# A change to a kernel

A Trainium2 kernel in raw Bass. Each change is traced through the code before it is run; then its result is given, and at the end why.

## The inputs

From the reference program:

~~~python
kernel_name = 'mk_gnn_ffn_d4_gnn_r32_3b1894'
~~~

The reference program's inputs, by name, type and shape:

~~~text
x: float32 [256, 768]
src: int32 [8192]
dst: int32 [8192]
edge_type_34: int32 [8192]
L0_gnn_W1: float32 [768, 6144]
L0_gnn_a_src1: float32 [8, 768]
L0_gnn_a_dst1: float32 [8, 768]
L0_gnn_b1: float32 [6144]
L0_gnn_W2: float32 [6144, 768]
L0_gnn_a_src2: float32 [1, 768]
L0_gnn_a_dst2: float32 [1, 768]
L0_gnn_b2: float32 [768]
L0_ffn_fc1_w: float32 [96, 768]
L0_ffn_fc1_b: float32 [96]
L0_ffn_fc2_w: float32 [768, 96]
L0_ffn_fc2_b: float32 [768]
L0_ffn_gate_pair: float32 [6, 2, 768]
L0_ffn_atom_in_w: float32 [5, 96, 768]
L0_ffn_atom_in_b: float32 [5, 96]
L0_ffn_atom_out_w: float32 [5, 768, 96]
L0_ffn_atom_out_b: float32 [5, 768]
L0_ffn_balance_bias: float32 [6, 2]
L1_gnn_W1: float32 [768, 6144]
L1_gnn_a_src1: float32 [8, 768]
L1_gnn_a_dst1: float32 [8, 768]
L1_gnn_b1: float32 [6144]
L1_gnn_W2: float32 [6144, 768]
L1_gnn_a_src2: float32 [1, 768]
L1_gnn_a_dst2: float32 [1, 768]
L1_gnn_b2: float32 [768]
L1_ffn_W1: float32 [512, 768]
L1_ffn_b1: float32 [512]
L1_ffn_W2: float32 [768, 512]
L1_ffn_b2: float32 [768]
L1_ffn_Wo: float32 [768, 768]
L1_ffn_bo: float32 [768]
L1_ffn_gamma: float32 [768]
L1_ffn_beta: float32 [768]
L2_gnn_W: float32 [768, 768]
L2_gnn_b: float32 [768]
L2_ffn_router_w: float32 [768, 8]
L2_ffn_router_b: float32 [8]
L2_ffn_w1: float32 [8, 768, 64]
L2_ffn_w2: float32 [8, 768, 64]
L2_ffn_w3: float32 [8, 64, 768]
L3_gnn_W_rel: float32 [34, 768, 768]
L3_gnn_W_root: float32 [768, 768]
L3_gnn_b_rgcn: float32 [768]
L3_gnn_W_gcn: float32 [768, 768]
L3_gnn_b_gcn: float32 [768]
L3_ffn_Wr: float32 [768, 8]
L3_ffn_br: float32 [8]
L3_ffn_W1: float32 [8, 768, 96]
L3_ffn_b1: float32 [8, 96]
L3_ffn_W2: float32 [8, 96, 768]
L3_ffn_b2: float32 [8, 768]
L3_ffn_ln_g: float32 [768]
L3_ffn_ln_b: float32 [768]
~~~

## The kernel

This version passes the check below. Parts that the changes do not touch are left out, as marked.

~~~python
from contextlib import ExitStack, contextmanager
import numpy as np
import concourse.bass as bass
from concourse import mybir
FP32 = mybir.dt.float32
BF16 = mybir.dt.bfloat16
FP32R = mybir.dt.float32r
INT32 = mybir.dt.int32
UINT32 = mybir.dt.uint32
ALU = mybir.AluOpType
ACT = mybir.ActivationFunctionType
AX = mybir.AxisListType
P = 128
N = 256
M = N // P
D = 768
K = D // P
E = 8192
ET = E // P
G = 4
RING = 3
HEADS = 8
# ... lines 23 to 30 left out
NCLS, ATOMS, FH = 6, 5, 96
INNER = 512
# ... lines 33 to 35 left out
CLASS_COLS = ATOMS * FH + 2 * NCLS
class Steps:
    def __init__(self, eng, sem):
        self.eng, self.sem, self.base, self.n = eng, sem, 0, 0
# ... lines 40 to 44 left out
    def loop(self, first, last, each):
        before = self.n
        with self.eng.Fori(first, last) as i:
            self.base, self.n = (i - first) * each + before, 0
            yield i
            assert self.n == each, self.n
        self.base, self.n = 0, before + (last - first) * each
def gnn_ffn_kernel(nc, t):
    ctx = ExitStack()
    with ctx:
        def sb(name, shape, dt=FP32):
            return ctx.enter_context(nc.sbuf_tensor(name, shape, dt))
        def sem(name):
            return ctx.enter_context(nc.semaphore(name))
        w_in = sb("w_in", [P, 2, 3, D])
        w_hi = sb("w_hi", [P, 2, K, D], FP32R)
        w_lo = sb("w_lo", [P, 2, K, D], FP32R)
        x_sb = sb("x_sb", [P, M, D])
        xT_hi = sb("xT_hi", [P, K, N], FP32R)
        xT_lo = sb("xT_lo", [P, K, N], FP32R)
        h_hi = sb("h_hi", [P, M, D], FP32R)
        h_lo = sb("h_lo", [P, M, D], FP32R)
        hid_hi = sb("hid_hi", [P, K, N], FP32R)
        hid_lo = sb("hid_lo", [P, K, N], FP32R)
        z_b = sb("z_b", [P, K, N])
        h_sb = z_b[:, :, :].rearrange("p (m a) n -> p m (a n)", m=M)
        neg_b = sb("neg_b", [P, K, N])
        xn = neg_b[:, :, :].rearrange("p (m a) n -> p m (a n)", m=M)
        b1_head = sb("b1_head", [P, K])
# ... lines 74 to 83 stand in the diff
        ones = sb("ones", [P, P])
        tril = sb("tril", [P, P])
        zero = sb("zero", [P, 512], BF16)
# ... lines 87 to 104 left out
        cnt = sb("cnt", [P, 2, M, N])
# ... lines 106 to 109 left out
        scal = sb("scal", [P, 4])
        scores_b = sb("scores_b", [P, 2, M, N])
# ... lines 112 to 115 left out
        aT_hi = sb("aT_hi", [P, M, N], FP32R)
        aT_lo = sb("aT_lo", [P, M, N], FP32R)
# ... lines 118 to 123 left out
        gp = hbias_bc[0:2 * NCLS, :]
        gnorm = sb("gnorm", [2 * NCLS, 1])
        gdiag = sb("gdiag", [2 * NCLS, 2 * NCLS])
        gsel = sb("gsel", [NCLS, 2, NCLS])
# ... lines 128 to 136 stand in the diff
        rb = sb("rb", [P, 8])
        lg = sb("lg", [P, 16, M, 8])
        outb = spare[:, 0:D].bitcast(BF16).rearrange("p (m n) -> p m n", m=M)
        deg = sb("deg", [P, M])
# ... lines 141 to 159 left out
        bank = [ctx.enter_context(nc.psum_tensor(f"bank{i}", [P, 512], FP32)) for i in range(8)]
# ... lines 161 to 165 left out
        w_high = [sem("w_high_0"), sem("w_high_1")]
        w_low = [sem("w_low_0"), sem("w_low_1")]
# ... lines 168 to 173 stand in the diff
        dve_step, pool_step, act_step = sem("dve_step"), sem("pool_step"), sem("act_step")
        consts = sem("consts")
# ... lines 176 to 180 left out
        e_cntT, e_deg, e_std, e_dinv = sem("e_cntT"), sem("e_deg"), sem("e_std"), sem("e_dinv")
        e_cntT_high, e_cntT_low = sem("e_cntT_high"), sem("e_cntT_low")
        seeded = sem("seeded")
        ln_var, ln_std, ln_xn, ln_t, ln_high, ln_low = [sem("ln_" + s) for s in ("var", "std", "xn", "t", "high", "low")]
        h_mm, h_kept, h_high, h_low = sem("h_mm"), sem("h_kept"), sem("h_high"), sem("h_low")
        scored, src_row, masked, exped, normed = [sem(s) for s in ("scored", "src_row", "masked", "exped", "normed")]
        aT_mm, aT_high, aT_low = sem("aT_mm"), sem("aT_high"), sem("aT_low")
        hid_high, hid_low = sem("hid_high"), sem("hid_low")
        att_mm, z_kept, z_neg, z_exp, elu = sem("att_mm"), sem("z_kept"), sem("z_neg"), sem("z_exp"), sem("elu")
        sum_mm, att2_mm, out_ready = sem("sum_mm"), sem("att2_mm"), sem("out_ready")
# ... lines 191 to 194 left out
        gp_diag, gp_turned, gp_high, gp_low = sem("gp_diag"), sem("gp_turned"), sem("gp_high"), sem("gp_low")
# ... lines 196 to 202 left out
        C_GAT, C_FFN0, C_FFN1, C_GCN2, C_FFN2, C_ROOT, C_REL, C_GCN3, C_FFN3 = (0, 20), 18, 38, 41, 42, 45, 46, 81, 82
        def nth(c):
            return c - 1 if c < C_GAT[1] else c - 3
        NTH_GAT = (0, 18)
        def half_of(c):
            return c % 2
        SHAPES = {C_FFN0: (P, (3, 3), (ATOMS + 1) * FH), C_FFN0 + 1: (FH + 1, (3, 3), D), C_FFN1: (P, (3, 3), INNER),
                  C_FFN1 + 1: (P, (3, 1), D), C_FFN2: (P, (3, 3), INNER), C_FFN2 + 1: (P, (3, 3), INNER),
                  C_FFN2 + 2: (P, (3, 1), D), C_FFN3 + 1: (HID3 + 1, (3, 3), D), C_FFN3 + 2: (HID3 + 1, (1, 1), D)}
        WHOLE = (P, (3, 3), D)
# ... lines 213 to 220 left out
        NODE_BANKS = [[(3, 0, 512, 0), (5, 0, 256, 512)], [(6, 0, 512, 0), (7, 0, 256, 512)]]
        SUM_BANKS = [[(0, 0, 512, 0), (2, 0, 256, 512)], [(1, 0, 512, 0), (2, 256, 512, 512)]]
        TURNED = [((2, 3), (1, 4)), ((0, 1), (4, 2)), ((0, 1), (2, 4)), ((0, 1), (2, 4)), ((2, 4), (6, 7)), ((0, 1), (4, 3)), ((1, 4), (6, 7))]
        PIECES = ((0, 512), (512, D))
# ... lines 225 to 230 left out
        SUMMED = [(0, SUM_BANKS[0][1]), (1, SUM_BANKS[1][1]), (0, SUM_BANKS[0][0]), (1, SUM_BANKS[1][0])]
# ... lines 232 to 301 left out
        def _(pool):
# ... lines 303 to 334 left out
            def add(b, g):
                pool.wait_ge(e_added, b * (16 * G) + (16 * g + 16))
# ... lines 337 to 340 left out
            def batch(b):
                index(b)
                for g in range(G):
                    add(b, g)
            pool.wait_ge(consts, NCONST)
            step(pool.tensor_copy(dump_i[:, :], pcol[:, :]))
            pool.wait_ge(cleared, 16 * 4)
# ... lines 348 to 355 stand in the diff
            n = nth(C_REL + REL)
            for p in range(2):
                pool.wait_ge(w_high[p], n)
                pool.wait_ge(w_low[p], n)
                for k in range(3):
                    pool.indirect_dma_start(
                        out=w_in[:, p, k, :], out_offset=None, in_=t["L3_gnn_W_rel"],
                        in_offset=bass.IndirectOffsetOnAxis(ap=xrow_i[:, 3 * p + k:3 * p + k + 1], axis=0)).then_inc(w_gathered[p], 16)
                if p == 0:
                    pool.wait_ge(e_added, 16 * ET + 16)
# ... lines 366 to 371 left out
        def _(pe):
            def mm(out, lhsT, rhs, start=True, stop=True, **kw):
                return pe.matmul(out, lhsT, rhs, start=start, stop=stop, **kw)
            def mm3(outs, lhsT, start, stop, **kw):
                for a in range(2):
                    for out, rhs in outs:
                        for b in range(2 - a):
                            last = mm(out, lhsT[a], rhs[b], start and a + b == 0, stop and a == 1, **kw)
                return last
            def part(hi, lo, *idx):
                return hi[idx], lo[idx]
# ... lines 383 to 387 left out
            def seed(banks):
                for b in banks:
                    last = mm(bank[b][:, :], zero[:, 0:P], zero[:, :], True, False, skip_group_check=True)
                return last
            def idle(b, n):
                for _ in range(n):
                    mm(bank[b][:, :], zero[:, 0:P], zero[:, :])
# ... lines 395 to 419 left out
            def nodes(m, banks, lhs, rhs, ready=lambda k: None):
                n = len(lhs)
                for k in range(n):
                    ready(k)
                    last = mm3([(bank[b][:, c0:c1], rhs(k, o, o + c1 - c0)) for (b, c0, c1, o) in banks[m]],
                               lhs[k], k == 0, k == n - 1)
                return last
            def node_tile(hi, lo, m, ks):
                return [(hi[:, k, m * P:(m + 1) * P], lo[:, k, m * P:(m + 1) * P]) for k in range(ks)]
            def of_w(half, rows_=P):
                return lambda k, c0, c1: (w_hi[0:rows_, half, k, c0:c1], w_lo[0:rows_, half, k, c0:c1])
            def of_h(sm, c0, c1):
                return h_hi[:, sm, c0:c1], h_lo[:, sm, c0:c1]
            def spread(u):
                pe.wait_ge(scored, u + 1)
                for m in range(M):
                    last = mm(bank[7][:, m * P:(m + 1) * P], scal[:, m:m + 1].to_broadcast([P, P]), ident[:, :])
                last.then_inc(src_row, 1)
            def turn(u):
                pe.wait_ge(normed, u + 1)
                for sm in range(M):
# ... lines 441 to 449 stand in the diff
                    if m == 0 and k % 3 == 0:
                        pe.wait_ge(w_low[k // 3], n + 1)
# ... lines 452 to 470 left out
                def up_second(steps):
                    for m, k in steps:
                        if k == 0:
                            pe.wait_ge(h_high, 9 * layer * 4 + 2 * m + 2)
                        if k == 3:
                            pe.wait_ge(w_low[1], n0 + 3)
# ... lines 477 to 479 left out
                def down(h, n, i0, i1):
                    for i in range(i0, i1):
                        m, k = i // K, i % K
                        if m == 0 and k % 2 == 0:
                            pe.wait_ge(hid_low, (h + HEADS * layer) * 3 + (k // 2 + 1))
                        if m == 0 and k % 3 == 0:
                            pe.wait_ge(w_low[k // 3], n + 1)
                        last = mm3([(bank[b][:, c0_:c1], of_w(0)(k, o, o + c1 - c0_)) for (b, c0_, c1, o) in SUM_BANKS[m]],
                                   part(hid_hi, hid_lo, slice(0, P), k, slice(m * P, (m + 1) * P)), False,
# ... lines 489 to 513 stand in the diff
                            for sm in range(M):
                                last = mm3([(bank[b][:, (k % 2) * N:(k % 2 + 1) * N], part(aT_hi, aT_lo, slice(0, P), sm))],
                                           of_h(sm, k * P, (k + 1) * P), sm == 0, sm == M - 1)
                        last.then_inc(att_mm, 1)
                def rest_of_second():
# ... lines 519 to 523 left out
                    spread(1 + 9 * layer)
# ... lines 525 to 531 stand in the diff
                    spread(h + 9 * layer)
# ... lines 533 to 539 stand in the diff
                else:
                    second = [(m, k) for m in range(M) for k in range(K)]
# ... lines 542 to 548 left out
                turn(9 * layer)
# ... lines 550 to 556 stand in the diff
                attend((0, 1, 2))
                up_second(second[before_sum:])
                pe.wait_ge(z_kept, 3 * HEADS * layer + 3)
                seed((0, 1, 2))
                rest_of_second()
# ... lines 562 to 583 stand in the diff
            turn_tile(0, 1)
            seed((0,) * 12)
            def count_batch(b):
# ... lines 587 to 589 left out
                for g in range(G):
                    for m in range(M):
                        last = mm(bank[m][:, 0:N + REL], all_dst[:, b % RING, g, m * P:(m + 1) * P], all_src[:, b % RING, g, :],
                                  False, False, skip_group_check=True)
                last.then_inc(e_used, 1)
            def count(step_of):
# ... lines 596 to 611 left out
                for m in range(M):
# ... lines 613 to 621 stand in the diff
                    pe.wait_ge(ln_low, 4 + k // 3 + 1)
# ... lines 623 to 811 left out
            nodes(0, NODE_BANKS, hidden(0), w_out, hidden_low).then_inc(w_used, 1)
            for j, mark in enumerate((f_mm[3], w_used)):
                nodes(0, [[(6 + j, 0, HALF, j * HALF)]], hidden(1), w_out).then_inc(mark, 1)
        @block.scalar
        def _(act):
            act.dma_start(bias_bc[:, :], t["L0_gnn_b2"].partition_broadcast(P)).then_inc(ld_bias, 16)
# ... lines 818 to 824 stand in the diff
            def row_bc(out, dram, mark):
                act.dma_start(out, dram.partition_broadcast(P)).then_inc(mark, 16)
            def load_heads(layer, h):
                for j, a in enumerate(("a_src1", "a_dst1")):
                    row_bc(a_bc[:, j, :], t[f"L{layer}_gnn_{a}"][bass.ds(h, 1), :].rearrange("a n -> (a n)"), ld_a)
            def load_key(b):
                act.wait_ge(b_same, b)
# ... lines 832 to 838 stand in the diff
            def high(n, free, half, shape=WHOLE, parts=(0, 1), loaded=None):
                rows_, tiles, cols = shape
                act.wait_ge(w_used, free)
                for p in parts:
                    act.wait_ge(w_full[p], (n if loaded is None else loaded) * 16)
# ... lines 844 to 847 left out
            def high_chunk(c, parts=(0, 1)):
                high(nth(c), used(c - 2), half_of(c), SHAPES.get(c, WHOLE), parts, nth(c) - (1 if c > C_REL + REL else 0))
            deviations = [0]
            def deviation(*tiles):
                for m in tiles:
                    deviations[0] += 1
                    act.wait_ge(ln_var, deviations[0])
                    keep(std[:, m:m + 1], mv[:, m, 1:2], ln_std, ACT.Sqrt, bias=LN_EPS)
            def evict_tile(i, m):
                for half in range(2):
                    act.wait_ge(ln_t, 4 * i + 2 * m + half + 1)
                    keep(turned_half(xT_hi, m, half), turned_bank(i, m, half), ln_high)
            def tile_by_tile(i):
                for m in range(M):
                    deviation(m)
                    evict_tile(i, m)
# ... lines 864 to 866 left out
            def attend(u, ahead):
                act.wait_ge(masked, u + 1)
                for m in range(M):
                    keep(prob[:, m, :], leaky[:, m, :], exped, ACT.Exp, bias=small[:, m:m + 1])
                ahead()
                act.wait_ge(aT_mm, u + 1)
                keep(flat(aT_hi[:, :, :]), bank[7][:, :], aT_high)
            def gat(layer, after):
                c0, n0, b0 = C_GAT[layer], NTH_GAT[layer], layer * HEADS
                def head(h, ahead, first_head=False, second_head=False, last_head=False):
                    u = h + 9 * layer
                    for m in range(0 if layer or not first_head else M, M):
                        if m == 0:
                            act.wait_ge(h_mm, h + (HEADS * layer + 1))
                        else:
                            act.wait_ge(w_used, h * 2 + used(c0))
                        keep_tile(m, h_sb, h_kept)
# ... lines 884 to 889 stand in the diff
                        high(n0 + 3, c0 + 4, 0, parts=(0,))
                    attend(u, ahead)
                    if not first_head:
# ... lines 893 to 898 stand in the diff
                    else:
# ... lines 900 to 929 left out
                    elif not first_head:
# ... lines 931 to 955 stand in the diff
            high(1, 1, 0)
# ... lines 957 to 961 left out
            act.dma_start(key_rows.rearrange("b (g n) -> (b g) n", g=G), key_t[:, :]).then_inc(key_put, 16)
# ... lines 963 to 980 left out
            keep(ramp_sum[:, 1, :], bank[1][:, 0:N], e_kept)
# ... lines 982 to 989 stand in the diff
            act.wait_ge(f_dve[0], 1)
# ... lines 991 to 1000 left out
            act.wait_ge(w_used, used(C_FFN0))
# ... lines 1002 to 1018 left out
            deviation(0)
# ... lines 1020 to 1025 stand in the diff
            row_bc(bias_bc[:, :], t["L2_gnn_b"], ld_bias)
            for c in range(INNER // P):
                act.wait_ge(*((f_mm[1], 1) if c < 2 else (w_used, used(C_FFN1))))
# ... lines 1029 to 1032 left out
            for c in range(K):
                act.wait_ge(*((f_mm[1], 2 + c // 2) if c < 4 else (w_used, used(C_FFN1 + 1))))
# ... lines 1035 to 1141 left out
        def _(dve):
            step = Steps(dve, dve_step)
            add_, mul, mx = ALU.add, ALU.mult, ALU.max
            def tt(out, a, b, op):
                return dve.tensor_tensor(out, a, b, op)
            def ts(out, a, s1, op0, s2=None, op1=None):
                return dve.tensor_scalar(out, a, s1, s2, op0, op1) if op1 is not None else dve.tensor_scalar(out, a, s1, None, op0)
            def dot(out, a, b, acc, op0=mul, op1=add_):
                return dve.tensor_tensor_reduce(out=out, in0=a, in1=b, scale=1.0, scalar=0.0, op0=op0, op1=op1, accum_out=acc)
            def low_of(out, whole, high_, mark):
                tt(out, whole, high_.bitcast(FP32), ALU.subtract).then_inc(mark, 1)
            def low(n, half, shape=WHOLE, parts=(0, 1)):
                rows_, tiles, cols = shape
                for p in parts:
                    dve.wait_ge(w_high[p], n + 1)
                    low_of(w_lo[0:rows_, half, 3 * p:3 * p + tiles[p], 0:cols], w_in[0:rows_, p, 0:tiles[p], 0:cols],
                           w_hi[0:rows_, half, 3 * p:3 * p + tiles[p], 0:cols], w_low[p])
            def low_chunk(c, parts=(0, 1)):
                low(nth(c), half_of(c), SHAPES.get(c, WHOLE), parts)
# ... lines 1161 to 1175 left out
            def scaled(m, before=0):
                dve.wait_ge(ln_std, moments_taken[0] - before)
                step(dve.reciprocal(rstd[:, m:m + 1], std[:, m:m + 1]))
                ts(xn[:, m, :], x_sb[:, m, :], mv[:, m, 0:1], ALU.subtract, rstd[:, m:m + 1], mul).then_inc(ln_xn, 1)
# ... lines 1180 to 1183 left out
                step(ts(xn[:, m, :], x_sb[:, m, :], mv[:, m, 0:1], ALU.subtract, rstd[:, m:m + 1], mul))
            def low_tile(i, m):
# ... lines 1186 to 1191 stand in the diff
                    last = tt(x_sb[:, m, :], x_sb[:, m, :], bias_bc[:, :], add_)
                step(last)
            def boundary(i, stream, bias=None, after_first=lambda: None, before_last=lambda: None, both=False):
# ... lines 1195 to 1205 left out
                    scaled(1)
                before_last()
# ... lines 1208 to 1241 stand in the diff
                step(last)
                if layer == 1:
                    step(ts(small[:, 2:4], small[:, 2:4], 1e-16, add_))
                step(dve.reciprocal(small[:, 4:6], small[:, 2:4]))
# ... lines 1246 to 1254 stand in the diff
                    last = dve.tensor_scalar(same[:, g, :], key_row[:, g, :], key[:, bass.ds(b * G + g, 1)], None, ALU.is_equal)
                last.then_inc(b_same, 1)
                dve.wait_ge(b_same, b + 1)
                dve.wait_ge(b_taken, b + 1)
                for g in range(G):
                    last = dot(same_w[:, g, :], same[:, g, :], tril[:, :], first[:, g:g + 1])
                step(last)
                ts(again[:, :], first[:, :], DUPLICATE, ALU.is_ge).then_inc(b_first, 1)
            def gat(layer):
                c0, n0 = C_GAT[layer], NTH_GAT[layer]
                step(ts(flat(mask[:, :, :]), flat(cnt[:, layer, :, :]), 0.0, ALU.is_equal, NONE, mul))
                def head(h, first_head=False, second_head=False, last_head=False):
                    b = h + HEADS * layer
                    step(dve.tensor_copy(b1_head[:, :], b1c[:, layer, bass.ds(h * K, K)]))
                    if first_head:
                        ahead = second_count if layer == 0 else lambda: None
                    elif second_head:
                        def ahead():
                            pass
                    else:
                        def ahead():
                            low(h * 2 + (n0 + 2), 1, parts=(0,))
                    def first_down():
                        low(n0 + 3, 0, parts=(1,))
                    scores(h + 9 * layer, layer, ahead, begun=first_head and layer == 0,
                           meanwhile=first_down if second_head else lambda: None)
# ... lines 1281 to 1286 stand in the diff
                        low(n0 + 3, 0, parts=(0,))
                    a = (h + HEADS * layer) * 3
                    def negative(j):
                        dve.wait_ge(z_kept, a + (j + 1))
                        ts(flat(neg_b[:, 2 * j:2 * j + 2, :]), flat(z_b[:, 2 * j:2 * j + 2, :]), 0.0, ALU.min).then_inc(z_neg, 1)
                    def unit(j):
                        dve.wait_ge(z_exp, a + (j + 1))
                        dve.scalar_tensor_tensor(flat(neg_b[:, 2 * j:2 * j + 2, :]), flat(neg_b[:, 2 * j:2 * j + 2, :]), -1.0,
                                                 flat(z_b[:, 2 * j:2 * j + 2, :]), add_, mx).then_inc(elu, 1)
                    def remainder(j):
                        dve.wait_ge(hid_high, a + (j + 1))
# ... lines 1298 to 1303 stand in the diff
                        unit(1)
                        remainder(0)
# ... lines 1306 to 1318 stand in the diff
                        low(h * 2 + (n0 + 3), 0)
# ... lines 1320 to 1322 left out
                head(1, second_head=True)
# ... lines 1324 to 1345 stand in the diff
                    last = tt(x_sb[:, m, o:o + c1 - c0], x_sb[:, m, o:o + c1 - c0], bank[b][:, c0:c1], add_)
# ... lines 1347 to 1356 left out
            dve.scalar_tensor_tensor(key[:, :], key[:, :], float(N), edge_f[:, 1, :], mul, add_).then_inc(key_made, 1)
# ... lines 1358 to 1375 left out
            first_out = scores_b[:, :, :, :].rearrange("p a m n -> p (a m n)")[:, 0:D]
# ... lines 1377 to 1387 stand in the diff
            dve.tensor_copy(rdeg[:, 0, :], bank[0][:, N:N + REL]).then_inc(e_mask, 1)
# ... lines 1389 to 1391 left out
            step(tt(ramp_step[:, :, 2:N + 1], ramp_sum[:, :, 1:N], ramp_sum[:, :, 0:N - 1], ALU.subtract))
# ... lines 1393 to 1400 stand in the diff
            step(last)
# ... lines 1402 to 1404 left out
            def own(ap):
                return tt(gsel[:, :, :], ap.rearrange("p (c r) -> p r c", r=2), diag, mul)
# ... lines 1407 to 1420 stand in the diff
            step(ts(gate[:, 12:15], gate[:, 8:11], 1e-12, mx))
# ... lines 1422 to 1428 left out
            tt(gate[:, 22:23], gate[:, 20:21], gate[:, 21:22], ALU.subtract).then_inc(f_dve[0], 1)
            step(tt(gate[:, 30:31], gate[:, 20:21], gate[:, 21:22], ALU.is_ge))
            ts(gate[:, 31:32], gate[:, 30:31], -1.0, mul, 1.0, add_)
            dve.wait_ge(f_act[0], 2 + ATOMS)
# ... lines 1433 to 1483 left out
            for j in range(2):
                dve.wait_ge(f_act[1], 4 * j + 4)
                low_of(hid_lo[:, 2 * j:2 * j + 2, :], z_b[:, 2 * j:2 * j + 2, :], hid_hi[:, 2 * j:2 * j + 2, :], f_dve[1])
# ... lines 1487 to 1492 stand in the diff
            for m in range(M):
# ... lines 1494 to 1766 left out
~~~

## The check

Each version is built for the chip and then run in the instruction-level simulator with its race detector on. The run must end, and the outputs must be finite and agree with the reference within bounds. A version can fail by a data race, a semaphore race, a deadlock, NaN or inf, wrong values, a read of memory that it has not written, or a refusal by the build. The simulator fills memory that was never written with NaN and refuses most reads of bytes that still belong to an earlier tile.

## Change 1, to the kernel above

~~~diff
--- before.py
+++ after.py
@@ -74,10 +74,15 @@
         spare = sb("spare", [P, RING * G * (N + REL) // 2])
         junk = spare[:, 0:D]
         ge = spare[:, 0:M * EXP3 * (HID3 + 1)].rearrange("p (m e h) -> p m e h", m=M, e=EXP3)
+        part_sum = spare[:, 0:M * D].rearrange("p (m n) -> p m n", m=M)
         a_bc = sb("a_bc", [P, 2, D])
+        last_a = sb("last_a", [P, 2, D])
+        last_wa = sb("last_wa", [P, 2 * K])
+        last_sum = sb("last_sum", [P, 2])
         gamma_bc, beta_bc = a_bc[:, 0, :], a_bc[:, 1, :]
         bias_bc = sb("bias_bc", [P, D])
         hbias_bc = sb("hbias_bc", [P, D])
+        last_w = hbias_bc
         b1c = sb("b1c", [P, 2, HEADS * K])
         sbias = sb("sbias", [P, 16])
         ident = sb("ident", [P, P])
@@ -128,9 +133,9 @@
         bb = sb("bb", [NCLS, 2])
         gate = sb("gate", [NCLS, 40])
         wdiag = sb("wdiag", [NCLS, 2, NCLS])
-        atoms = sb("atoms", [NCLS, CLASS_COLS])
+        atoms = spare[0:NCLS, D:D + CLASS_COLS]
         hat = sb("hat", [FH + 1, ATOMS * NCLS])
-        zt = spare[0:FH + 1, D:D + ATOMS * P]
+        zt = scores_b[0:FH + 1, :, :, :].rearrange("p a m n -> p (a m n)")[:, 0:ATOMS * P]
         rw = sb("rw", [P, K * 8])
         rw_hi = sb("rw_hi", [P, K * 8], FP32R)
         rw_lo = sb("rw_lo", [P, K * 8], FP32R)
@@ -168,6 +173,7 @@
         w_used = sem("w_used")
         ld_x, ld_edge, ld_const = sem("ld_x"), sem("ld_edge"), sem("ld_const")
         ld_a, ld_bias = sem("ld_a"), sem("ld_bias")
+        ld_last_a, ld_last_w, last_low = sem("ld_last_a"), sem("ld_last_w"), sem("last_low")
         ld_mid, ld_gate = sem("ld_mid"), sem("ld_gate")
         ld_ct = [sem("ld_ct0"), sem("ld_ct1")]
         zeroed, cleared = sem("zeroed"), sem("cleared")
@@ -348,8 +354,20 @@
             pool.indirect_dma_start(
                 out=cells, out_offset=bass.IndirectOffsetOnAxis(ap=dump_i[:, :], axis=0),
                 in_=zrow[:, 0:1], in_offset=None, compute_op=ALU.add).then_inc(e_added, 16)
-            with step.loop(0, ET // G, 3) as b:
+            def low(c):
+                rows_, tiles, cols = SHAPES[c]
+                for p in range(2):
+                    pool.wait_ge(w_high[p], nth(c) + 1)
+                    pool.tensor_tensor(w_lo[0:rows_, half_of(c), 3 * p:3 * p + tiles[p], 0:cols], w_in[0:rows_, p, 0:tiles[p], 0:cols],
+                                       w_hi[0:rows_, half_of(c), 3 * p:3 * p + tiles[p], 0:cols].bitcast(FP32),
+                                       ALU.subtract).then_inc(w_low[p], 1)
+            with step.loop(0, HEADS - 1, 3) as b:
                 batch(b)
+            low(C_FFN0)
+            with step.loop(HEADS - 1, 2 * HEADS - 1, 3) as b:
+                batch(b)
+            low(C_FFN1)
+            batch(2 * HEADS - 1)
             pool.wait_ge(x_rows, 1)
             pool.tensor_copy(xrow_i[:, :], xrow_f[:, :]).then_inc(x_ready, 1)
             pool.wait_ge(x_ready, 1)
@@ -441,9 +459,9 @@
                     for m in range(M):
                         last = pe.transpose(bank[7][:, sm * N + m * P:sm * N + (m + 1) * P], alpha[:, m, sm * P:(sm + 1) * P], ident[:, :])
                 last.then_inc(aT_mm, 1)
-            def parts_kept(u):
-                pe.wait_ge(aT_low, u + 1)
-                pe.wait_ge(h_low, u * 2 + 2)
+            def parts_kept(layer, h):
+                pe.wait_ge(aT_low, h + 9 * layer + 1)
+                pe.wait_ge(h_low, (h + HEADS * layer) * 2 + 2)
             def gat(layer, between=None):
                 c0, n0, b0 = C_GAT[layer], NTH_GAT[layer], layer * HEADS
                 def step_of(m, banks, k, n, half, first=False):
@@ -489,25 +507,47 @@
                                    False, skip_group_check=True)
                     if i1 == M * K:
                         last.then_inc(w_used, 1)
+                def last_source(k):
+                    if k % 2 == 0:
+                        pe.wait_ge(elu, (HEADS - 1 + HEADS * layer) * 3 + k // 2 + 1)
+                    mm(bank[7][:, 0:N], last_wa[:, 2 * k:2 * k + 1].to_broadcast([P, P]), neg_b[:, k, :], False, False, skip_group_check=True)
+                    for m in range(M):
+                        mm(bank[7][:, N + m:N + m + 1], neg_b[:, k, m * P:(m + 1) * P], last_wa[:, 2 * k + 1:2 * k + 2],
+                           False, k == K - 1, skip_group_check=True)
+                def last_spread():
+                    pe.wait_ge(scored, HEADS + 9 * layer + 1)
+                    for m in range(M):
+                        last = mm(bank[7][:, m * P:(m + 1) * P], scal[:, m:m + 1].to_broadcast([P, P]), ident[:, :],
+                                  False, True, skip_group_check=True)
+                    last.then_inc(src_row, 1)
                 def down_last(h, n):
-                    for _ in range(8):
-                        mm(bank[1][:, :], zero[:, 0:P], zero[:, :], False, False, skip_group_check=True)
+                    seed((7,))
+                    for k in range(4):
+                        last_source(k)
                     weights(n)
-                    for j in range(3):
-                        pe.wait_ge(hid_low, (h + HEADS * layer) * 3 + j + 1)
-                        if j == 1:
-                            continue
-                        for m, (b, c0_, c1, o) in SUMMED:
-                            for k in ((0, 1) if j == 0 else (2, 3, 4, 5)):
-                                last = mm3([(bank[b][:, c0_:c1], of_w(1)(k, o, o + c1 - c0_))],
-                                           part(hid_hi, hid_lo, slice(0, P), k, slice(m * P, (m + 1) * P)), False,
-                                           k == K - 1, skip_group_check=True)
-                            if j == 0:
-                                continue
-                            if b == 1:
-                                last.then_inc(w_used, 2)
-                            elif (b, m) != (2, 0):
-                                last.then_inc(sum_mm, 1)
+                    pe.wait_ge(h_kept, (HEADS + 9 * layer) * 4 + 4)
+                    def piece(i, ks):
+                        m, (b, c0_, c1, o) = SUMMED[i]
+                        for k in ks:
+                            last = mm3([(bank[b][:, c0_:c1], of_w(1)(k, o, o + c1 - c0_))],
+                                       part(hid_hi, hid_lo, slice(0, P), k, slice(m * P, (m + 1) * P)), False,
+                                       k == K - 1, skip_group_check=True)
+                        return last
+                    pe.wait_ge(hid_low, (h + HEADS * layer) * 3 + 1)
+                    piece(0, (0, 1))
+                    piece(1, (0, 1))
+                    for k in (4, 5):
+                        last_source(k)
+                    piece(2, (0, 1))
+                    piece(3, (0, 1))
+                    last_spread()
+                    pe.wait_ge(hid_low, (h + HEADS * layer) * 3 + 3)
+                    piece(0, (2, 3, 4, 5))
+                    piece(1, (2, 3, 4, 5)).then_inc(sum_mm, 1)
+                    piece(2, (2, 3, 4, 5)).then_inc(sum_mm, 1)
+                    piece(3, (2, 3, 4))
+                    turn(HEADS + 9 * layer)
+                    piece(3, (5,)).then_inc(w_used, 2)
                 def attend(banks=(5, 3, 4)):
                     for j, b in enumerate(banks):
                         for k in (2 * j, 2 * j + 1):
@@ -525,7 +565,7 @@
                     first_down(6, 10)
                     turn(1 + 9 * layer)
                     first_down(10, 12)
-                    parts_kept(1 + 9 * layer)
+                    parts_kept(layer, 1)
                     attend()
                 def rest_of(h):
                     down(h - 1, h * 2 + (n0 + 1), 0, 3)
@@ -533,7 +573,7 @@
                     down(h - 1, h * 2 + (n0 + 1), 3, 9)
                     turn(h + 9 * layer)
                     down(h - 1, h * 2 + (n0 + 1), 9, M * K)
-                    parts_kept(h + 9 * layer)
+                    parts_kept(layer, h)
                     attend()
                 if layer == 0:
                     second = [(m, k) for k0 in (0, 3) for m in range(M) for k in range(k0, k0 + 3)]
@@ -550,7 +590,7 @@
                 up_second(second[before_turn:before_sum])
                 if layer == 0:
                     idle(2, 3)
-                parts_kept(9 * layer)
+                parts_kept(layer, 0)
                 if layer == 0:
                     pe.wait_ge(e_mask, 1)
                     pe.wait_ge(e_kept, 2)
@@ -562,22 +602,23 @@
                 with pe.Fori(2, HEADS) as h:
                     up(h, h * 2 + n0)
                     rest_of(h)
-                down_last(HEADS - 1, n0 + 2 * HEADS)
-                idle(4, 4)
-                spread(HEADS + 9 * layer)
                 if layer == 0:
                     pe.wait_ge(ld_gate, 16)
                     for k in range(K):
-                        pe.transpose(bank[4][:, k * 2 * NCLS:(k + 1) * 2 * NCLS], gp[:, k * P:(k + 1) * P], ident[0:2 * NCLS, 0:2 * NCLS])
+                        last = pe.transpose(bank[6][:, k * 2 * NCLS:(k + 1) * 2 * NCLS], gp[:, k * P:(k + 1) * P], ident[0:2 * NCLS, 0:2 * NCLS])
+                    last.then_inc(gp_turned, 1)
+                else:
+                    idle(6, 2)
+                down_last(HEADS - 1, n0 + 2 * HEADS)
+                pe.wait_ge(aT_low, HEADS + 9 * layer + 1)
+                for m in range(M):
+                    if layer == 0 and m == 1:
+                        pe.wait_ge(gp_low, 1)
+                    nodes(m, NODE_BANKS, [part(aT_hi, aT_lo, slice(0, P), sm, slice(m * P, (m + 1) * P)) for sm in range(M)],
+                          of_h, lambda sm: pe.wait_ge(last_low, 4 * layer + 3 + sm)).then_inc(att2_mm, 1)
+                if layer == 0:
                     pe.wait_ge(gp_diag, 1)
-                    mm(bank[4][0:NCLS, K * 2 * NCLS:(K + 1) * 2 * NCLS], ones[0:2 * NCLS, 0:NCLS], gdiag[:, :]).then_inc(gp_turned, 1)
-                idle(3, 18 if layer == 0 else 20)
-                pe.wait_ge(h_high, (HEADS + 9 * layer) * 4 + 4)
-                turn(HEADS + 9 * layer)
-                parts_kept(HEADS + 9 * layer)
-                for m in range(M):
-                    nodes(m, NODE_BANKS, [part(aT_hi, aT_lo, slice(0, P), sm, slice(m * P, (m + 1) * P)) for sm in range(M)],
-                          of_h).then_inc(att2_mm, 1)
+                    mm(bank[4][0:NCLS, 0:2 * NCLS], ones[0:2 * NCLS, 0:NCLS], gdiag[:, :]).then_inc(gp_turned, 1)
             pe.wait_ge(consts, NCONST)
             seed((0,)).then_inc(e_used, RING)
             turn_tile(0, 0)
@@ -613,9 +654,8 @@
                     last = mm(bank[m][:, :], zero[:, 0:P], zero[:, :], False, True, skip_group_check=True)
                 last.then_inc(e_cnt, 1)
             gat(0, count)
-            pe.wait_ge(gp_low, 2)
             turn_tile(1, 0, 4)
-            idle(4, 2)
+            idle(2, 2)
             chunk(C_FFN0)
             for k in range(K):
                 if k % 3 == 0:
@@ -818,7 +858,6 @@
             act.dma_start(b1c[:, 0, :], t["L0_gnn_b1"]).then_inc(ld_const, 16)
             act.dma_start(b1c[:, 1, :], t["L1_gnn_b1"]).then_inc(ld_const, 16)
             act.dma_start(bb[:, :], t["L0_ffn_balance_bias"]).then_inc(ld_const, 16)
-            act.dma_start(gp, t["L0_ffn_gate_pair"].rearrange("c r n -> (c r) n")).then_inc(ld_gate, 16)
             act.dma_start(sbias[0:FH, 0:ATOMS + 1], t["ffn0_bias"]).then_inc(ld_const, 16)
             act.dma_start(sbias[:, 6:10], t["L1_ffn_b1"]).then_inc(ld_const, 16)
             act.dma_start(sbias[:, 10:16], t["L1_ffn_b2"]).then_inc(ld_const, 16)
@@ -832,7 +871,9 @@
                 act.dma_start(flat(key_row[:, :, :]), key_rows[bass.ds(b, 1), :].rearrange("a n -> (a n)").partition_broadcast(P)).then_inc(ld_key, 16)
             def load_last(layer):
                 for j, a in enumerate(("a_src2", "a_dst2")):
-                    row_bc(a_bc[:, j, :], t[f"L{layer}_gnn_{a}"][0, :], ld_a)
+                    row_bc(last_a[:, j, :], t[f"L{layer}_gnn_{a}"][0, :], ld_last_a)
+            def load_last_w(layer, h):
+                act.dma_start(last_w[:, :], t[f"L{layer}_gnn_W2"][bass.ds((HEADS - 1) * D + (h - 1) * P, P), :]).then_inc(ld_last_w, 16)
             def keep(out, ps, mark, func=ACT.Copy, **kw):
                 act.activation(out, ps, func, **kw).then_inc(mark, 1)
             odd_rows = [0, 0]
@@ -884,6 +925,8 @@
                         keep_tile(m, h_hi, h_high)
                     if second_head and layer == 0:
                         high(n0 + 3, c0 + 4, 0, parts=(1,))
+                    if second_head and layer == 1:
+                        load_key(HEADS)
                     if not first_head:
                         high(h * 2 + (n0 + 2), h * 2 + (c0 + 3), 1, parts=(0,))
                     elif layer == 1:
@@ -893,6 +936,11 @@
                         high(h * 2 + (n0 + 2), h * 2 + (c0 + 3), 1, parts=(1,))
                         if second_head:
                             load_key(1 + HEADS * layer)
+                        if last_head:
+                            act.wait_ge(w_used, c0 + 18)
+                            for m in range(M):
+                                for (b, c0_, c1, o) in SUM_BANKS[m]:
+                                    keep(part_sum[:, m, o:o + c1 - c0_], bank[b][:, c0_:c1], h_kept)
                     elif layer == 0:
                         high(n0 + 2, 1, 1, parts=(1,))
                         high(n0 + 3, c0 + 4, 0, parts=(0,))
@@ -931,25 +979,36 @@
                         high(h * 2 + (n0 + 3), h * 2 + (c0 + 4), 0)
                 def tables(h):
                     load_heads(layer, h + 1)
-                    load_key(h + HEADS * layer)
+                    load_last_w(layer, h)
+                    if h is not second:
+                        load_key(h + HEADS * layer)
                 def last_tables():
-                    load_last(layer)
                     load_key(HEADS - 1 + HEADS * layer)
-                head(0, (lambda: load_heads(layer, 1)) if layer == 0 else (lambda: tables(0)), first_head=True)
-                head(1, lambda: load_heads(layer, 2), second_head=True)
+                    if layer == 0:
+                        act.dma_start(gp, t["L0_ffn_gate_pair"].rearrange("c r n -> (c r) n")).then_inc(ld_gate, 16)
+                second = 1
+                head(0, lambda: load_heads(layer, 1), first_head=True)
+                head(1, lambda: tables(second), second_head=True)
                 with act.Fori(2, HEADS - 1) as h:
                     head(h, lambda: tables(h))
                 head(HEADS - 1, last_tables, last_head=True)
-                for i, (m, (b, c0_, c1, o)) in enumerate(SUMMED):
+                def sum_high(i):
+                    m, (b, c0_, c1, o) = SUMMED[i]
                     act.wait_ge(*((w_used, used(c0 + 17)) if b == 1 else (sum_mm, 2 * layer + max(i, 1))))
-                    for out, mark in ((h_sb, h_kept), (h_hi, h_high)):
-                        keep(out[:, m, o:o + c1 - c0_], bank[b][:, c0_:c1], mark)
+                    keep(h_hi[:, m, o:o + c1 - c0_], bank[b][:, c0_:c1], h_high)
+                u = HEADS + 9 * layer
                 if layer == 0:
                     act.wait_ge(gp_turned, 1)
                     keep(w_hi[:, 0, :, FFN0_COLS:FFN0_COLS + 2 * NCLS],
-                         bank[4][:, 0:K * 2 * NCLS].rearrange("p (k c) -> p k c", k=K), gp_high)
-                attend(HEADS + 9 * layer, after)
-                high_chunk(c0 + 19)
+                         bank[6][:, 0:K * 2 * NCLS].rearrange("p (k c) -> p k c", k=K), gp_high)
+                sum_high(0)
+                sum_high(1)
+                def third_and_after():
+                    after()
+                    sum_high(2)
+                attend(u, third_and_after)
+                sum_high(3)
+                high_chunk(c0 + 19, parts=(0,))
             deviation(0, 1)
             evict_tile(0, 0)
             evict_tile(0, 1)
@@ -982,8 +1041,16 @@
             keep(rdeg[:, 1, :], bank[1][:, N:N + REL], e_kept)
             act.wait_ge(key_put, 16)
             act.dma_start(flat(key_row[:, :, :]), key_rows[0, :].partition_broadcast(P)).then_inc(ld_key, 16)
-            gat(0, lambda: load_heads(1, 0))
-            tile_by_tile(1)
+            def next_layer():
+                load_heads(1, 0)
+                load_last(1)
+            load_last(0)
+            gat(0, next_layer)
+            deviation(0)
+            evict_tile(1, 0)
+            deviation(1)
+            high_chunk(C_FFN0 + 1, parts=(1,))
+            evict_tile(1, 1)
             row_bc(bias_bc[:, :], t["L1_gnn_b2"], ld_bias)
             act.wait_ge(e_deg, 1)
             keep(sd[:, :], deg[:, :], e_std, ACT.Sqrt)
@@ -1020,6 +1087,7 @@
             deviation(1)
             evict_tile(3, 0)
             evict_tile(3, 1)
+            high_chunk(C_FFN1 + 1, parts=(1,))
             row_bc(hbias_bc[:, :], t["L1_ffn_bo"], ld_mid)
             row_bc(gamma_bc[:, :], t["L1_ffn_gamma"], ld_mid)
             row_bc(beta_bc[:, :], t["L1_ffn_beta"], ld_mid)
@@ -1186,6 +1254,8 @@
                 for half in range(2):
                     dve.wait_ge(ln_high, 4 * i + 2 * m + half + 1)
                     low_of(turned_half(xT_lo, m, half), turned_bank(i, m, half), turned_half(xT_hi, m, half), ln_low)
+            def biased_tile(m):
+                step(tt(x_sb[:, m, :], x_sb[:, m, :], bias_bc[:, :], add_))
             def biased(bias):
                 dve.wait_ge(ld_bias, 16 * (bias + 1))
                 for m in range(M):
@@ -1208,34 +1278,28 @@
                 low_tile(i, 1)
                 if bias is not None:
                     biased(bias)
-            def tile_kept(u, m, mark, together=False):
-                dve.wait_ge(mark, u * 4 + (m + 3 if together else 2 * m + 2))
-            def tile_dots(u, m, out, together=False):
-                dve.wait_ge(ld_a, u * 32 + 32)
+            def tile_kept(u, m, mark):
+                dve.wait_ge(mark, u * 4 + (2 * m + 2))
+            def tile_dots(u, layer, m, out):
+                dve.wait_ge(ld_a, (u - layer) * 32 + 32)
                 for j in range(2):
-                    tile_kept(u, m, h_kept, together)
+                    tile_kept(u, m, h_kept)
                     last = dot(out, h_sb[:, m, :], a_bc[:, j, :], scal[:, 2 * j + m:2 * j + m + 1])
                     if (j, m) == (0, 1):
                         last.then_inc(scored, 1)
                         dve.wait_ge(scored, u + 1)
                     else:
                         step(last)
-            def tile_low(u, m, together=False):
-                tile_kept(u, m, h_high, together)
+            def tile_low(u, m):
+                tile_kept(u, m, h_high)
                 low_of(h_lo[:, m, :], h_sb[:, m, :], h_hi[:, m, :], h_low)
-            def scores(u, layer, ahead, together=False, begun=False, meanwhile=lambda: None):
-                if not begun:
-                    for m in range(M):
-                        tile_dots(u, m, junk[:, :], together)
-                    tile_low(u, 0, together)
-                meanwhile()
-                dve.wait_ge(src_row, u + 1)
+            def softmax(u, layer, meanwhile):
                 for m in range(M):
                     last = dve.scalar_tensor_tensor(score[:, m, :], bank[7][:, 0:N], scal[:, 2 + m:3 + m], mask[:, m, :], add_, add_)
                 step(last)
                 step(dve.scalar_tensor_tensor(flat(leaky[:, :, :]), flat(score[:, :, :]), 0.2, flat(score[:, :, :]), mul, mx))
                 dve.tensor_reduce(small[:, 0:M], leaky[:, :, :], AX.X, mx, negate=True).then_inc(masked, 1)
-                tile_low(u, 1, together)
+                meanwhile()
                 for m in range(M):
                     dve.wait_ge(exped, u * 2 + m + 1)
                     last = dot(score[:, m, :], prob[:, m, :], cnt[:, layer, m, :], small[:, 2 + m:3 + m])
@@ -1246,9 +1310,49 @@
                 for m in range(M):
                     last = ts(alpha[:, m, :], score[:, m, :], small[:, 4 + m:5 + m], mul)
                 last.then_inc(normed, 1)
-                ahead()
+            def turned_low(u):
                 dve.wait_ge(aT_high, u + 1)
                 low_of(flat(aT_lo[:, :, :]), bank[7][:, :], flat(aT_hi[:, :, :]), aT_low)
+            def scores(u, layer, ahead, begun=False, meanwhile=lambda: None):
+                if not begun:
+                    for m in range(M):
+                        tile_dots(u, layer, m, junk[:, :])
+                    tile_low(u, 0)
+                meanwhile()
+                dve.wait_ge(src_row, u + 1)
+                softmax(u, layer, lambda: tile_low(u, 1))
+                ahead()
+                turned_low(u)
+            def last_scores(layer, ahead):
+                u = HEADS + 9 * layer
+                trash = scores_b[:, :, :, :].rearrange("p a m n -> p (a m n)")[:, 0:D]
+                def sum_low(i):
+                    m, (b, c0, c1, o) = SUMMED[i]
+                    dve.wait_ge(h_high, u * 4 + max(i + 1, 2))
+                    low_of(h_lo[:, m, o:o + c1 - c0], bank[b][:, c0:c1], h_hi[:, m, o:o + c1 - c0], last_low)
+                def first_pieces():
+                    sum_low(0)
+                    sum_low(1)
+                dve.wait_ge(h_kept, u * 4 + 4)
+                for j in range(2):
+                    for m in range(M):
+                        last = dot(trash, part_sum[:, m, :], last_a[:, j, :], scal[:, 2 * j + m:2 * j + m + 1])
+                        if (j, m) == (0, 1):
+                            last.then_inc(scored, 1)
+                            dve.wait_ge(scored, u + 1)
+                        else:
+                            step(last)
+                dve.wait_ge(src_row, u + 1)
+                step(tt(scal[:, 2:4], scal[:, 2:4], bank[7][:, N:N + M], add_))
+                softmax(u, layer, first_pieces)
+                sum_low(2)
+                ahead()
+                turned_low(u)
+                sum_low(3)
+            def last_weights(layer, h, j):
+                if j == 0:
+                    dve.wait_ge(ld_last_w, h * 16 + (HEADS - 2) * 16 * layer)
+                dot(spare[:, j * D:(j + 1) * D], last_w[:, :], last_a[:, j, :], last_sum[:, j:j + 1])
             def batch_firsts(b):
                 dve.wait_ge(ld_key, b * 16 + 16)
                 for g in range(G):
@@ -1281,6 +1385,9 @@
                     if second_head:
                         batch_firsts(b - 1)
                         low(h * 2 + (n0 + 2), 1, parts=(0,))
+                    if last_head:
+                        dve.wait_ge(ld_bias, 16 * (layer + 1))
+                        biased_tile(0)
                     if not first_head or layer == 0:
                         low(h * 2 + (n0 + 2), 1, parts=(1,))
                     if first_head:
@@ -1298,6 +1405,8 @@
                         low_of(hid_lo[:, 2 * j:2 * j + 2, :], neg_b[:, 2 * j:2 * j + 2, :], hid_hi[:, 2 * j:2 * j + 2, :], hid_low)
                     if first_head or last_head:
                         negative(0)
+                        if last_head:
+                            biased_tile(1)
                         negative(1)
                         unit(0)
                         negative(2)
@@ -1306,13 +1415,17 @@
                         unit(2)
                         remainder(1)
                         remainder(2)
-                        if last_head:
-                            batch_firsts(b)
+                        if first_head and layer == 1:
+                            batch_firsts(HEADS - 1)
                     else:
-                        for stage in (negative, unit):
-                            for j in range(3):
-                                stage(j)
+                        for j in range(3):
+                            negative(j)
+                            if j < 2:
+                                last_weights(layer, h, j)
+                        for j in range(3):
+                            unit(j)
                         batch_firsts(b)
+                        dve.tensor_copy(last_wa[:, bass.ds((h - 1) * 2, 2)], last_sum[:, :])
                         for j in range(3):
                             remainder(j)
                     if not first_head and not last_head:
@@ -1324,22 +1437,21 @@
                 with step.loop(2, HEADS - 1, 9 + layer) as h:
                     head(h)
                 head(HEADS - 1, last_head=True)
-                low_chunk(c0 + 18)
-                biased(layer)
+                last_scores(layer, pairs if layer == 0 else lambda: None)
                 if layer == 0:
-                    dve.wait_ge(ld_gate, 16)
                     step(dot(junk[0:2 * NCLS, :], gp, gp, gnorm[:, 0:1]))
                     ts(gdiag[:, :], ident[0:2 * NCLS, 0:2 * NCLS], gnorm[:, 0:1], mul).then_inc(gp_diag, 1)
-                    dve.tensor_reduce(deg[:, :], cnt[:, 0, :, :], AX.X, add_).then_inc(e_deg, 1)
-                scores(HEADS + 9 * layer, layer, pairs if layer == 0 else lambda: None, together=True)
                 def stream(m, parts):
                     dve.wait_ge(att2_mm, 2 * layer + m + 1)
                     return to_stream(m, parts)
                 if layer == 0:
-                    boundary(1, stream, after_first=squares, before_last=lambda: low_chunk(c0 + 19, parts=(0,)))
+                    boundary(1, stream, after_first=squares, before_last=degrees)
                 else:
                     boundary(3, stream, both=True)
                     low_chunk(c0 + 19, parts=(0,))
+            def degrees():
+                low_chunk(C_FFN0 + 1, parts=(0,))
+                dve.tensor_reduce(deg[:, :], cnt[:, 0, :, :], AX.X, add_).then_inc(e_deg, 1)
             def to_stream(m, parts):
                 for j in parts:
                     b, c0, c1, o = NODE_BANKS[m][j]
@@ -1377,11 +1489,11 @@
             for b in range(1, ET // G):
                 hot(b, range(ACT_RAMPS, G))
                 if b == 7:
-                    tile_dots(0, 0, first_out)
+                    tile_dots(0, 0, 0, first_out)
                     tile_low(0, 0)
                 if b == 11:
                     low(2, 1, parts=(0,))
-            tile_dots(0, 1, first_out)
+            tile_dots(0, 0, 1, first_out)
             dve.wait_ge(e_cnt, 1)
             dve.tensor_copy(ramp_sum[:, 0, :], bank[0][:, 0:N])
             dve.memset(ramp_step[:, :, 0:1], 0.0)
@@ -1393,8 +1505,7 @@
             def counted(layer):
                 return tt(cnt[:, layer, :, :], ramp_step[:, :, 1:N + 1], ramp_step[:, :, 0:N], ALU.subtract)
             def second_count():
-                counted(1)
-                step(dve.memset(zt, 0.0))
+                step(counted(1))
             step(counted(0))
             for m in range(M):
                 last = tt(cnt[:, 0, m, m * P:(m + 1) * P], cnt[:, 0, m, m * P:(m + 1) * P], ident[:, :], add_)
@@ -1407,14 +1518,15 @@
             def pairs():
                 new = slice(FFN0_COLS, FFN0_COLS + 2 * NCLS)
                 dve.wait_ge(gp_high, 1)
-                low_of(w_lo[:, 0, :, new], bank[4][:, 0:K * 2 * NCLS].rearrange("p (k c) -> p k c", k=K), w_hi[:, 0, :, new], gp_low)
-                own(bank[4][0:NCLS, K * 2 * NCLS:(K + 1) * 2 * NCLS]).then_inc(gp_low, 1)
-                dve.wait_ge(gp_low, 2)
-                step(dve.tensor_reduce(gate[:, 1:3], gsel[:, :, :], AX.X, add_))
+                low_of(w_lo[:, 0, :, new], bank[6][:, 0:K * 2 * NCLS].rearrange("p (k c) -> p k c", k=K), w_hi[:, 0, :, new], gp_low)
             def squares():
                 dve.wait_ge(ln_xn, 2 * 1 + 1)
+                dve.wait_ge(gp_turned, 2)
+                step(own(bank[4][0:NCLS, 0:2 * NCLS]))
+                step(dve.tensor_reduce(gate[:, 1:3], gsel[:, :, :], AX.X, add_))
                 dot(junk[0:NCLS, :], cls, cls, gate[:, 0:1]).then_inc(f_dve[0], 1)
             gat(0)
+            dve.memset(zt, 0.0)
             step(dve.memset(hrow[FH:FH + 1, :], 1.0))
             dve.wait_ge(ld_const, 16 * 6)
             dve.wait_ge(f_act[0], 1)
@@ -1487,6 +1599,7 @@
             dve.wait_ge(ld_mid, LD_MID[1])
             plus_beta()
             low_chunk(C_FFN1 + 2)
+            batch_firsts(2 * HEADS - 1)
             step(ts(flat(rsel[:, :, :]), flat(rdeg[:, :, :]), EXACT, ALU.is_gt))
             step(ts(flat(rinv[:, :, :]), flat(rdeg[:, :, :]), 1.0, mx))
             step(dve.reciprocal(flat(rinv[:, :, :]), flat(rinv[:, :, :])))
~~~

### Trace

**Step 1. Hunks in order.**
- Buffers: `part_sum` becomes a view of `spare`. `last_a`, `last_wa` and `last_sum` are new. `last_w` aliases `hbias_bc`.
- `atoms` moves into `spare`, and `zt` moves into `scores_b`.
- Semaphores `ld_last_a`, `ld_last_w` and `last_low` are added.
- Pool takes over `low(C_FFN0)` and `low(C_FFN1)`, between batch loops 0..6, 7..14 and batch 15.
- PE: `parts_kept` counts differently. `down_last` is rebuilt around `last_source`, `last_spread` and `piece`. The gate transposes go to bank 6 and the gdiag product to bank 4.
- ACT: `gp` is loaded late. `load_last` targets `last_a`, and `load_last_w` is new. `part_sum` is evicted, `sum_high` is new, and key loads are re-placed.
- DVE: `softmax`, `turned_low`, `last_scores` and `last_weights` appear. Bias is added per tile, and `degrees`, `pairs` and `squares` are rearranged.

**Step 2. Sizes.** REL is 34, so `spare` has 12*290/2 = 1740 columns. `part_sum` needs 1536, and `atoms` ends at 768+492 = 1260. `zt` needs 640 of the 1024 columns of `scores_b`. Net SBUF growth is 6144+48+8-1968, about 4.2 KB. The total cannot be formed.

**Step 3. Two engines on `w_low`.** Could DVE's increment for chunk 19 satisfy PE's wait meant for Pool's chunk 18? `high` waits `w_full[p]` at (n)*16. The one visible loader, Pool's gather, waits `w_high[p], n` and `w_low[p], n` before overwriting `w_in`. If the ordinary loads do the same, Pool's low of chunk 18 precedes load 19, ACT's high 19, and DVE's low 19. Those loads are left out, so no fault can be claimed here.

**Step 4. Key batches.**
- Layer 0: key 0 is preloaded and `load_key(1)` is in head 1. `tables(1)` skips its key because `h is not second` is false. Heads 2..6 load 2..6, and the last head loads 7.
- DVE takes batches 0 and 1 in head 1, and 2..6 in the loop. Batch 7 goes to head 0 of layer 1.
- Layer 1: `load_key(HEADS)` gives 8, then 9, then 10..14, then 15. DVE takes 8 and 9 in head 1, 10..14 in the loop, and 15 after `low_chunk(C_FFN1 + 2)`.
- Pool's 7 + 8 + 1 batches match, so the counts close without a cycle.

**Step 5. DVE steps per looped head.** `b1_head` is 1, the dots 3, score and leaky 2, the sums 1 (+1 in layer 1), the reciprocal 1, and the batch 1. That is 9 + layer, which equals `step.loop(2, HEADS - 1, 9 + layer)`. `last_weights` adds no step.

**Step 6. `h_low`, `h_high`, `h_kept`, `last_low`.** Ordinary heads raise `h_low` by 2 and the last stage raises none, so (h+8*layer)*2+2 is right. The last stage raises `h_kept` by 4 through `part_sum` and `h_high` by 4 through `sum_high`. `last_low` rises in the order m0, m1, m0, m1, so waits at 4*layer+3 and +4 match sm=0 and sm=1.

**Step 7. Banks.** Pieces 0 and 1 share bank 2, and `sum_mm` rises only after piece 1. `sum_low(0)` waits for `h_high` at u*4+2, after ACT has read bank 2 twice. Banks 0 and 1 use +3 and +4. PE waits `h_kept` at +4 before adding to banks evicted into `part_sum`. Bank 6 is protected before the second `nodes` by `pe.wait_ge(gp_low, 1)`. These close.

**Step 8. `last_w` and `last_wa`.** `load_last_w(layer, h)` runs for h=1..6 with rows 7*768+(h-1)*128. DVE waits `ld_last_w` at h*16 + 96*layer: 16 for the first, 96 for h=6, 112 for layer 1's first. Each total is the full count of all loads so far. Reloading is ordered after the previous read because ACT issues it behind `masked` of the next head. `last_wa[:, (h-1)*2..]` covers all six tiles, and PE reads it after `elu` of head 7. The `gp` load likewise follows head 7's `masked`, so it cannot strike a live `last_w` read.

**Step 9. `last_a`.** Who orders its load before its first read? The writer is `row_bc(last_a[:, j, :], ..., ld_last_a)`, called by `load_last(0)` just before `gat(0, next_layer)` and by `load_last(1)` inside `next_layer`. Each call raises `ld_last_a` by 32, giving 32 and then 64.

The readers are `dot(spare[:, j * D:(j + 1) * D], last_w[:, :], last_a[:, j, :], ...)` in `last_weights`, first at head 1, and `dot(trash, part_sum[:, m, :], last_a[:, j, :], ...)` in `last_scores`.

In `last_weights` the only wait is `dve.wait_ge(ld_last_w, ...)`. In `last_scores` the waits before the dots are `dve.wait_ge(h_kept, u * 4 + 4)` and, inside the dots, `scored` and those of `step`. `tile_dots` waits `ld_a`, which `load_last` no longer raises. The name `ld_last_a` is new in this diff, so unchanged omitted lines cannot wait on it. Among the added lines it appears only at its declaration and in `load_last`. No wait on it exists.

**Step 10. Does another edge cover it?** `last_a` and `last_w` are both loaded from the ACT queue, `last_a` first, and DVE waits for the later one. The Trainium skill, in "DMA: Bandwidth & Descriptors", says completion is not FIFO per issuing engine, and that the completion semaphore is the order an author has. It does describe the semaphore write as following earlier writes of the same SDMA engine. But each DMA uses its own k engines, set by its access patterns, so one DMA's full count is no general promise about another. ACT never waits for the `last_a` load either. The DMA write and DVE's read of `last_a` remain unordered. In layer 1 the same gap would admit layer 0's vector.

**Step 11. Likely values.** Head 1 starts well after the layer-0 load, so the data would normally have landed. NaN or stale values are thus less likely than the detector's report of an unordered write and read.

**Step 12. Remaining.** `load_last(1)` follows layer 1-independent `masked` of u=8, after DVE's `part_sum` dots, so its overwrite is behind the old reads. `squares` waits `gp_turned` at 2 and PE waits `gp_diag`, which DVE raises after `last_scores`; no cycle results. The `atoms` writer is left out.

**Step 13. Weighing.** The missing wait on `ld_last_a` is present on every schedule and is first met in head 1 of layer 0, in `last_weights`. The forecast is a data race on `last_a` between the ACT-queued DMA and the Vector dot. The residual doubt is whether the detector credits queue order between the `last_a` and `last_w` loads.

Verdict before the run: it fails with a data race (chance of passing: 12 in 100).

### Result

The version passed the check.

## Why change 1 passed

A near version failed with a data race:

~~~text
PsumBankConflict: PSUM bank conflict (core 0): DVE READ(bank2) and the earlier Activation READ(bank2) both use PSUM bank 2, partitions 0-31, and nothing orders them: the earlier instruction is Activation instruction #320 and engine DVE is only synchronized with Activation instructions through #319.
Prior Instruction I-4282 : ACT Activation wait:S[sum_mm]>=1 out=[dt.float32r@h_hi_set+1280:[[1536, 128], [1, 256]]] in=[dt.float32@bank2_set+256:[[512, 128], [1, 256]], 0, 1, 0] func=ActivationFunctionType.Copy  update:S[h_high]++1
[cut]
~~~

From that version to this one:

~~~diff
--- before.py
+++ after.py
@@ -1329,5 +1329,5 @@
                 def sum_low(i):
                     m, (b, c0, c1, o) = SUMMED[i]
-                    dve.wait_ge(h_high, u * 4 + i + 1)
+                    dve.wait_ge(h_high, u * 4 + max(i + 1, 2))
                     low_of(h_lo[:, m, o:o + c1 - c0], bank[b][:, c0:c1], h_hi[:, m, o:o + c1 - c0], last_low)
                 def first_pieces():
~~~

The tightest place is PSUM bank 2. `SUMMED` puts pieces 0 and 1 both there: `(2, 0, 256, 512)` and `(2, 256, 512, 512)`. ACT may evict both once `sum_mm` has its first increment, since `max(i, 1)` gives the same wait for i = 0 and 1. DVE then reads the bank in `sum_low`.

The line that keeps this right is `dve.wait_ge(h_high, u * 4 + max(i + 1, 2))`. With u = 8 both early pieces wait for 34, so DVE enters bank 2 only after both ACT reads.

The near version waited `u * 4 + i + 1`, which is 33 for i = 0. That covers `sum_high(0)` only. Its message names the other read: `bank2_set+256` into `h_hi_set+1280`, which is m = 1, column 512, piece 1. DVE was synchronized through #319 and the ACT read was #320.

The columns differ, but the rule is by bank and quadrant, two reads included. The message states it, and the Trainium skill's PSUM page agrees: ScalarE-read with VectorE-read collides even at disjoint columns.

The other thin place is `last_a`, which no wait on `ld_last_a` guards. The wait on `ld_last_w`, for a later DMA from the same ACT queue, likely stands in for it.

On a chip. No chip run of this version is shown, and a pass in the simulator leaves that open.

The trace in hindsight. The forecast was wrong. Step 10 went wrong. Step 9 is true, in that nothing waits on `ld_last_a`, but step 10 set aside the edge through `dve.wait_ge(ld_last_w, h * 16 + (HEADS - 2) * 16 * layer)` because "each DMA uses its own k engines", without working out k.

`last_a[:, j, :]` is filled by `partition_broadcast(P)` over 128 partitions, and `last_w` is 128 rows. By the DMA page's rule both get k = 16, on the same engines. That page says each engine's semaphore write lands only after its earlier writes. `load_last` is issued before the same layer's first `load_last_w`, so the full `ld_last_w` count covers it. The page's example of completion out of issue order is a later k = 1 DMA against an earlier k = 16 one. How the detector credits this is not shown; the pass only fits it.

Step 13 therefore called a covered read a fault on every schedule. Step 7 closed bank 2 correctly. Step 12 omitted the removed `dve.wait_ge(ld_gate, 16)`: PE's wait, then `gp_turned` and `gp_high`, cover the `gp` dot.

To carry over. When a load loses its own wait, compute k for it and for the later same-queue DMA that is waited on before calling a race. When two engines evict pieces sharing a PSUM bank, check that the second waits for all the first's reads of that bank.
